# A change to a kernel

A Trainium2 kernel in raw Bass. Each change is traced through the code before it is run; then its result is given, and at the end why.

## The inputs

From the reference program:

~~~python
kernel_name = 'mk_seq_preln_d1_jaxref_r8_30298d'
_drawn_inputs = setup_inputs
def setup_inputs(seed: int=0):
    np.random.seed(seed)
    _w = jnp.asarray
    def _L0_attn_setup():
        import jax, jax.numpy as jnp
        import numpy as np
        D_MODEL = 128
        N_HEADS = 16
        D_HEAD = D_MODEL // N_HEADS
        B, L = (2, 256)
        key = jax.random.key(seed)
        ks = jax.random.split(key, 9)
        s = 1.0 / np.sqrt(D_MODEL)
        inp = {'x': jax.random.normal(ks[0], (B, L, D_MODEL), dtype=jnp.float32)}
        for i, name in enumerate(['wq', 'wk', 'wv', 'wo']):
            inp[name + '_w'] = jax.random.normal(ks[1 + 2 * i], (D_MODEL, D_MODEL), dtype=jnp.float32) * s
            inp[name + '_b'] = jax.random.normal(ks[2 + 2 * i], (D_MODEL,), dtype=jnp.float32) * 0.01
        return inp
    _L0_attn_in = _L0_attn_setup()
    def _L0_ffn_setup():
        import jax, jax.numpy as jnp
        import numpy as np
        NUM_EXPERTS = 8
        TOP_K = 2
        key = jax.random.key(seed)
        ks = jax.random.split(key, 6)
        B, S, D, H, E = (4, 128, 128, 256, NUM_EXPERTS)
        x = jax.random.normal(ks[0], (B, S, D), dtype=jnp.float32)
        Wg = jax.random.normal(ks[1], (D, E), dtype=jnp.float32) * 0.02
        W1 = jax.random.normal(ks[2], (E, D, H), dtype=jnp.float32) * 0.02
        b1 = jax.random.normal(ks[3], (E, H), dtype=jnp.float32) * 0.02
        W2 = jax.random.normal(ks[4], (E, H, D), dtype=jnp.float32) * 0.02
        b2 = jax.random.normal(ks[5], (E, D), dtype=jnp.float32) * 0.02
        return {'x': x, 'Wg': Wg, 'W1': W1, 'b1': b1, 'W2': W2, 'b2': b2}
    _L0_ffn_in = _L0_ffn_setup()
    _d = {'L0_attn_x': _L0_attn_in['x'], 'L0_attn_wq_w': _L0_attn_in['wq_w'], 'L0_attn_wq_b': _L0_attn_in['wq_b'], 'L0_attn_wk_w': _L0_attn_in['wk_w'], 'L0_attn_wk_b': _L0_attn_in['wk_b'], 'L0_attn_wv_w': _L0_attn_in['wv_w'], 'L0_attn_wv_b': _L0_attn_in['wv_b'], 'L0_attn_wo_w': _L0_attn_in['wo_w'], 'L0_attn_wo_b': _L0_attn_in['wo_b'], 'L0_ffn_Wg': _L0_ffn_in['Wg'], 'L0_ffn_W1': _L0_ffn_in['W1'], 'L0_ffn_b1': _L0_ffn_in['b1'], 'L0_ffn_W2': _L0_ffn_in['W2'], 'L0_ffn_b2': _L0_ffn_in['b2']}
    _x0 = _d['L0_attn_x']
    _d['L0_attn_x'] = jax.random.normal(jax.random.fold_in(jax.random.key(seed), 1), (8, 512, 128), dtype=_x0.dtype)
    del _x0
    return _d
def setup_inputs(seed=0):
    import zlib
    import numpy as np
    out = dict(_drawn_inputs(seed))
    spreads = {}
    factors = {'L0_attn_wq_b': 5.877,
     'L0_attn_wk_b': 8.0,
     'L0_attn_wv_b': 8.0,
     'L0_attn_wo_b': 200.0,
     'L0_ffn_Wg': 21.42,
     'L0_ffn_W1': 24.238,
     'L0_ffn_b1': 178.831,
     'L0_ffn_W2': 8.0,
     'L0_ffn_b2': 200.0}
    for name, (base, spread) in spreads.items():
        noise = np.random.default_rng([zlib.crc32(name.encode()), seed]).standard_normal(out[name].shape)
        drawn = base * np.exp(spread * noise) if base else spread * noise
        out[name] = jnp.asarray(drawn.astype(out[name].dtype))
    for name, factor in factors.items():
        out[name] = (out[name] * factor).astype(out[name].dtype)
    return out
~~~

## The kernel

This version passes the check below. Parts that the changes do not touch are left out, as marked.

~~~python
from contextlib import ExitStack
import concourse.bass as bass
from concourse import mybir
ALU = mybir.AluOpType
ACT = mybir.ActivationFunctionType
AX_X = mybir.AxisListType.X
F32 = mybir.dt.float32
BF16 = mybir.dt.bfloat16
I32 = mybir.dt.int32
U32 = mybir.dt.uint32
P = 128
HEADS = 16
DH = P // HEADS
EPS = 1e-5
def wait(eng, sem, value, most=None):
    if isinstance(value, int):
        value = value if most is None else min(value, most)
        if value <= 0:
            return
    eng.wait_ge(sem, value)
def tile_slots(stages, n_tiles):
    lags = [lag for lag, _ in stages]
    for s in range(min(lags), n_tiles + max(lags)):
        for lag, stage in stages:
            if 0 <= s - lag < n_tiles:
                stage(s - lag)
def preln_linear_attention_moe(nc, x, w_qkv, b_qkv, w_o, b_o, w_gate, w1, b1, w2, b2, out):
    B, L, D = x.shape
    E, _, H = w1.shape
    T = L // P
    N = B * T
    TOKENS = N * P
    HC = H // P
    OUTER = D * DH
    K = 2
    ROW = D + 2
    REGION = TOKENS + P
    PAD_BLOCK = E * REGION
    NOWHERE = K * TOKENS
    G = 16
    W = 4
    READ = 8
    STATE_AFTER = 7
    BLOCKS = (K * TOKENS + E * (P - 1)) // P
    EARLY = 5
    FIRST = (K * EARLY * L - E * (P - 1)) // P
    FIRST -= FIRST % READ
    REST = BLOCKS - FIRST
    STEPS = 2
    RING = 4
    OUTER_RING = 4
    QKV_RING = 3 * T
    AHEAD = [range(0, T), range(T, 2 * T), range(2 * T, N)]
    assert D == P and T == 4 and H == HC * P
    with ExitStack() as ctx:
        def sb(name, shape, dt=F32):
            return ctx.enter_context(nc.sbuf_tensor(name, shape, dt))
        def sem(name):
            return ctx.enter_context(nc.semaphore(name))
        dispatched = nc.dram_tensor("dispatched", [PAD_BLOCK + P, ROW], F32, kind="Internal").ap()
        returned = nc.dram_tensor("returned", [K * TOKENS, D], F32, kind="Internal").ap()
        ident = sb("ident", [P, P])
        causal = sb("causal", [P, P])
        earlier = sb("earlier", [P, P], BF16)
        ones = sb("ones", [P, P], BF16)
        headmask = sb("headmask", [P, P])
        expert_no = sb("expert_no", [P, E])
        region_of = sb("region_of", [1, E])
        region_h = sb("region_h", [P, E], BF16)
        block_no = sb("block_no", [1, BLOCKS])
        block_row = sb("block_row", [1, BLOCKS])
        padding = sb("padding", [P, ROW])
        wqkv_sb = sb("wqkv_sb", [P, 3 * D])
        bias_bc = sb("bias_bc", [P, 4 * D])
        bias_high = sb("bias_high", [P, 4 * D], BF16)
        bias_rest = sb("bias_rest", [P, 4 * D])
        bias_middle = sb("bias_middle", [P, 4 * D], BF16)
        bias_parts = sb("bias_parts", [P, 4 * D], BF16)
        wo_sb = sb("wo_sb", [P, D])
        wg_sb = sb("wg_sb", [P, E])
        w1_sb = sb("w1_sb", [P, E * H])
        b1_col = sb("b1_col", [P, E * HC])
        w2_sb = sb("w2_sb", [P, HC, E * D])
        b2_bc = sb("b2_bc", [P, E * D])
        b2_high = sb("b2_high", [P, E * D], BF16)
        b2_middle = sb("b2_middle", [P, E * D], BF16)
        b2_parts = sb("b2_parts", [P, E * D], BF16)
        x_sb = sb("x_sb", [P, N * D])
        eps = sb("eps", [P, 1])
        first_log = sb("first_log", [P, 1])
        log1 = sb("log1", [P, N])
        log2 = sb("log2", [P, N])
        stats = sb("stats", [P, N, 6])
        mv = sb("mv", [P, N, 2])
        norm = sb("norm", [P, N, 2])
        back = sb("back", [P, N * K * D])
        xn = sb("xn", [P, RING, D])
        xnT = sb("xnT", [P, RING, P])
        qT = sb("qT", [P, T, P])
        qkv = sb("qkv", [P, QKV_RING, 3 * D])
        outer = back[:, 0:OUTER_RING * OUTER].rearrange("p (r f) -> p r f", r=OUTER_RING)
# ... lines 102 to 148 left out
        ps = ctx.enter_context(nc.psum_tensor("ps", [P, 8, 512], F32))
# ... lines 150 to 174 left out
        prod_done, o_done, oT_mm, oT_done = sem("prod_done"), sem("o_done"), sem("oT_mm"), sem("oT_done")
        att_mm, x2_done = sem("att_mm"), sem("x2_done")
        mean2_done, spread2_done, log2_done, rstd2_done, norm2_done = (
            sem("mean2_done"), sem("spread2_done"), sem("log2_done"), sem("rstd2_done"), sem("norm2_done"))
# ... lines 179 to 194 left out
        def tile(g):
            return x_sb[:, g * P:(g + 1) * P]
        def states(g):
            return (T - 1) * (g // T) + g % T if g >= 0 else 0
        def returns(t):
            return (BLOCKS - t - 1) // G + 1
        def batches(g):
            return (g + 1) // T if g >= 0 else 0
        def heads(ap):
            return ap.rearrange("p (h a) -> p h a", h=HEADS)
        def bcast(ap):
            return ap.partition_broadcast(P)
# ... lines 207 to 209 left out
        N_FILLS = 6
        N_CONSTS = 8
        block = ctx.enter_context(nc.Block())
        def apart(eng):
            eng.sem_inc(passed, 1)
        def read(engine, numbers, most):
            return nc.values_load_multi_w_load_instructions(
                numbers, engines=[engine], min_val=0, max_val=most,
                skip_runtime_bounds_check_because="the table's steps bound them")[1]
        def block_step(stages, k):
            for lag, stage in stages:
                if 0 <= k - lag < BLOCKS:
                    stage(k - lag)
        def numbers(table, n):
            part, at = (0, n) if n < FIRST else (1, n - FIRST)
            last = min(at + READ, (FIRST, REST)[part])
            return part, table[part][0:1, at:last]
        @block.sync
        def _(sp):
            def load_x(b):
                return sp.dma_start(x_sb[:, b * T * D:(b + 1) * T * D].rearrange("p (t d) -> p t d", t=T), x_t[b])
# ... lines 231 to 247 left out
            def load_block(n):
# ... lines 249 to 256 left out
                if n == 0:
                    sp.wait_ge(dispatch_first, 16 * K * T * EARLY)
                if n == FIRST:
                    sp.wait_ge(pads_done, 16 * (E + 1))
                    sp.wait_ge(dispatch_rest, 16 * K * (N - T * EARLY))
                wait(sp, return_done[n % G], 16 * (n // G))
                sp.dma_start(xt[:, n % G, :], dispatched[bass.ds(row_of[n], P), :]).then_inc(xt_in[n % G], 16)
# ... lines 264 to 272 left out
        def _(pool):
# ... lines 274 to 295 left out
            def outer_product(g):
                if g % 2:
                    return
                wait(pool, qkv_done, g + 1)
                wait(pool, run_done, g + 1 - OUTER_RING)
                k = heads(qkv[:, g % QKV_RING, D:2 * D]).unsqueeze(2).to_broadcast([P, HEADS, DH, DH])
                v = heads(qkv[:, g % QKV_RING, 2 * D:3 * D]).unsqueeze(3).to_broadcast([P, HEADS, DH, DH])
                pool.tensor_tensor(outer[:, g % OUTER_RING, :].rearrange("p (h b a) -> p h b a", h=HEADS, b=DH), k, v,
                                   ALU.mult).then_inc(outer_pool, 1)
                if g == 0:
                    pool.iota(padding[:, D:ROW].bitcast(I32), pattern=[[0, ROW - D]], base=NOWHERE, channel_multiplier=0).then_inc(consts, 1)
                    pool.iota(block_no[:, :], pattern=[[1, BLOCKS]], base=0, channel_multiplier=0,
                              allow_small_or_imprecise_dtypes=True).then_inc(consts, 1)
                    pool.iota(block_row[:, :], pattern=[[P, BLOCKS]], base=0, channel_multiplier=0,
                              allow_small_or_imprecise_dtypes=True).then_inc(consts, 1)
                    pool.memset(one_row[:, :], 1.0).then_inc(consts, 1)
            def dispatch(g):
                wait(pool, slot_done, batches(g - g % T + T - 1))
                wait(pool, rows_done, g + 1)
                wait(pool, chosen_done, g + 1)
                apart(pool)
                for k in range(K):
                    pool.indirect_dma_start(
                        out=dispatched[:, :], out_offset=bass.IndirectOffsetOnAxis(ap=slot[:, g * K + k:g * K + k + 1], axis=0),
                        in_=rows[:, g, k, :], in_offset=None).then_inc(dispatch_first if g < T * EARLY else dispatch_rest, 16)
            def b2_split(g):
                if g == 3:
                    pool.wait_ge(b2_in, 16)
                    pool.memset(b2_parts[:, :], 0.0).then_inc(b2_step, 1)
                    pool.tensor_copy(b2_high[:, :], b2_bc[:, :]).then_inc(b2_step, 1)
                elif g == 5:
                    pool.wait_ge(b2_step, 2)
                    pool.tensor_tensor(b2_bc[:, :], b2_bc[:, :], b2_high[:, :], ALU.subtract).then_inc(b2_step, 1)
                elif g == 7:
                    pool.wait_ge(b2_step, 3)
                    pool.tensor_copy(b2_middle[:, :], b2_bc[:, :]).then_inc(b2_step, 1)
                elif g == 9:
                    pool.wait_ge(b2_step, 4)
                    pool.wait_ge(outer_pool, 5)
                    pool.tensor_copy(b2_parts[0:1, :], b2_high[0:1, :]).then_inc(b2_done, 1)
                    pool.wait_ge(b2_done, 1)
                    pool.tensor_copy(b2_parts[32:33, :], b2_middle[32:33, :]).then_inc(b2_done, 1)
                    pool.wait_ge(b2_done, 2)
                    pool.tensor_tensor(b2_parts[64:65, :], b2_bc[64:65, :], b2_middle[64:65, :], ALU.subtract).then_inc(b2_done, 1)
                    pool.wait_ge(b2_done, 3)
            def send_back(n):
                wait(pool, y_done, n + 1)
                apart(pool)
                pool.indirect_dma_start(
                    out=returned[:, :], out_offset=bass.IndirectOffsetOnAxis(ap=xt[:, n % G, D:D + 1].bitcast(I32), axis=0),
                    in_=y_sb[:, n % G, :], in_offset=None,
                    bounds_check=K * TOKENS - 1, oob_is_err=False).then_inc(return_done[n % G], 16)
            sent = 0
            for s in range(N + 16):
                if s >= 16:
                    dispatch(s - 16)
                if s < N:
                    outer_product(s)
                    b2_split(s)
                more = 2 if s == T * (EARLY + 1) + 15 else 1 if s >= T * (EARLY + 1) + 16 else 0
                for _ in range(more):
                    send_back(sent)
                    sent += 1
            for n in range(sent, BLOCKS):
                send_back(n)
        @block.scalar
        def _(act):
            act.wait_ge(bias_step, 1)
            for part in range(3):
                act.dma_start(bias_bc[32 * part:32 * part + 1, 0:3 * D], b_qkv.rearrange("(one n) -> one n", one=1)).then_inc(bias_in, 16)
                act.dma_start(bias_bc[32 * part:32 * part + 1, 3 * D:4 * D], b_o.rearrange("(one n) -> one n", one=1)).then_inc(bias_in, 16)
            act.wait_ge(eps_done, 1)
            act.preload_act_table_set("natural_log_exp_and_others")
            act.activation(first_log[:, :], eps[:, :], ACT.Ln).then_inc(first_done, 1)
            def deviation1(n):
                own = AHEAD[n]
                act.wait_ge(stats_done, own.stop)
                act.activation(log1[:, own.start:own.stop], mv[:, own.start:own.stop, 1], ACT.Ln, bias=eps[:, 0:1]).then_inc(log1_done, 1)
                act.wait_ge(log1_done, n + 1)
                act.activation(norm[:, own.start:own.stop, 0], log1[:, own.start:own.stop], ACT.Exp, scale=-0.5).then_inc(rstd_done, 1)
            def deviations_ahead(g):
                if g == 0 or g == 3:
                    deviation1(1 if g == 0 else 2)
            def mean2_out(g):
                wait(act, x2_done, g + 1)
                act.activation(unread[:, 0, :], tile(g), ACT.Identity, scale=-1.0 / D,
                               accum_out=mean2[:, g:g + 1]).then_inc(mean2_done, 1)
            def spread2_out(g):
                wait(act, mean2_done, g + 1)
                act.activation(unread[:, 1, :], tile(g), ACT.Square, bias=mean2[:, g:g + 1],
                               accum_out=spread2[:, g:g + 1]).then_inc(spread2_done, 1)
            def variance_log2(g):
                wait(act, spread2_done, g + 1)
                act.activation(log2[:, g:g + 1], spread2[:, g:g + 1], ACT.Ln, bias=eps[:, 0:1], scale=1.0 / D).then_inc(log2_done, 1)
            def scale2_out(g):
                wait(act, log2_done, g + 1)
                act.activation(norm2[:, g, 0:1], log2[:, g:g + 1], ACT.Exp, scale=-0.5).then_inc(rstd2_done, 1)
            def shift2_out(g):
                wait(act, rstd2_done, g + 1)
                act.activation(norm2[:, g, 1:2], mean2[:, g:g + 1], ACT.Identity, scale=norm2[:, g, 0:1]).then_inc(norm2_done, 1)
            def chosen(g):
                if g % T < T - 1:
                    return
                b = g // T
                wait(act, ids_done, 1)
                wait(act, grec_done, b + 1)
                for u in range(T):
                    act.activation(rows[:, g + 1 - T + u, :, D + 1], top[:, u, 0:K], ACT.Identity,
                                   scale=grec[:, u:u + 1]).then_inc(chosen_done, 1)
            def normalize(g):
                wait(act, norm_done, 1 + (g >= AHEAD[1].start) + (g >= AHEAD[2].start))
                wait(act, T1_done, g + 1 - RING)
                act.activation(xn[:, g % RING, :], tile(g), ACT.Identity, bias=norm[:, g, 1:2],
                               scale=norm[:, g, 0:1]).then_inc(xn_done, 1)
            def xnT_out(g):
                wait(act, T1_done, g + 1)
                wait(act, qkv_mm, g + 1 - RING)
                act.activation(xnT[:, g % RING, :], ps_T1, ACT.Identity).then_inc(xnT_done, 1)
            def qkv_out(g):
                old = g - QKV_RING
                wait(act, qkv_mm, g + 1)
                wait(act, outer_pool, old // 2 + 1)
                wait(act, outer_dve, (old + 1) // 2)
                wait(act, prod_done, old + 1)
                wait(act, kv_done, states(old - old % T + T - 1))
                act.activation(qkv[:, g % QKV_RING, :], ps_qkv, ACT.Identity).then_inc(qkv_done, 1)
            def exponentials(g):
                if g % T < T - 1:
                    return
                wait(act, shift_done, batches(g))
                wait(act, topi_done, g + 1 - T)
                wait(act, gsum_done, batches(g) - 1)
                act.activation(expd[:, :, :], shifted[:, :, :], ACT.Exp).then_inc(exp_done, 1)
            def rows_out(g):
                wait(act, norm2_done, g + 1)
                wait(act, x2_done, g + 1)
                act.activation(rows[:, g, :, 0:D], tile(g).unsqueeze(1).to_broadcast([P, K, D]), ACT.Identity,
                               bias=norm2[:, g, 1:2], scale=norm2[:, g, 0:1]).then_inc(rows_done, 1)
            def qT_out(g):
                if g % T == 0:
                    return
                wait(act, qT_mm, states(g))
                wait(act, oT_mm, g + 1 - T)
                act.activation(qT[:, g % T, :], ps_qT, ACT.Identity).then_inc(qT_done, 1)
            def oT_out(g):
                wait(act, oT_mm, g + 1)
                wait(act, att_mm, g + 1 - RING)
                act.activation(oT[:, g % RING, :], ps_oT, ACT.Identity).then_inc(oT_done, 1)
            def xn2T_out(g):
                wait(act, T2_done, g + 1)
                wait(act, lg_mm, g + 1 - RING)
                act.activation(xn2T[:, g % RING, :], ps_T2, ACT.Identity).then_inc(xn2T_done, 1)
            bias_at = {}
            def bias_registers(n):
                if n % READ == 0:
                    part, at = numbers(b1_at, n)
                    act.wait_ge(table_done[part], 3)
                    bias_at.update(enumerate(read(mybir.EngineType.Activation, at, (E - 1) * HC), n))
            def xT_out(n):
                wait(act, TX_done, n + 1)
                wait(act, h_mm, n + 1 - W)
                act.activation(xT[:, n % W, :], ps_x, ACT.Identity).then_inc(xT_done, 1)
            def hT_out(n):
                wait(act, h_mm, n + 1)
                wait(act, y_mm, n + 1 - W)
                if n == 0:
                    act.wait_ge(w_ffn, (2 + HC) * 16)
                for c in range(HC):
                    act.activation(hT[:, n % W, c, :], ps_h[n % 2][:, c * P:(c + 1) * P], ACT.Relu,
                                   bias=b1_col[:, bass.ds(bias_at[n] + c, 1)]).then_inc(hT_done, 1)
            block_stages = [(1, xT_out), (3, hT_out), (-3, bias_registers)]
            tile_stages = [(10, mean2_out), (12, exponentials), (10, spread2_out), (0, qkv_out), (10, variance_log2), (11, xn2T_out), (10, scale2_out),
                           (-1, xnT_out), (10, shift2_out), (6, qT_out), (10, rows_out), (-2, normalize), (7, oT_out), (13, chosen),
                           (-2, deviations_ahead)]
            deviation1(0)
            k = -3
            for s in range(-2, N + 13):
                for lag, stage in tile_stages:
                    if 0 <= s - lag < N:
                        stage(s - lag)
                if s >= N + 4:
                    for _ in range(STEPS):
                        block_step(block_stages, k)
                        k += 1
            for k in range(k, BLOCKS + 3):
                block_step(block_stages, k)
            for b in range(B):
                act.wait_ge(both_added, b + 1)
                act.dma_start(out_t[b], x_sb[:, b * T * D:(b + 1) * T * D].rearrange("p (t d) -> p t d", t=T)).then_inc(stored, 16)
        @block.vector
        def _(dve):
            dve.memset(bias_bc[:, :], 0.0).then_inc(bias_step, 1)
            dve.memset(eps[:, :], EPS).then_inc(eps_done, 1)
            dve.memset(ident[:, :], 0.0).then_inc(fills, 1)
            dve.memset(causal[:, :], 1.0).then_inc(fills, 1)
            dve.memset(headmask[:, :], 1.0).then_inc(fills, 1)
            dve.memset(earlier[:, :], 1.0).then_inc(fills, 1)
            dve.memset(region_h[:, :], 0.0).then_inc(fills, 1)
            dve.memset(padding[:, :], 0.0).then_inc(fills, 1)
            dve.memset(ones[:, :], 1.0).then_inc(bias_done, 1)
            dve.memset(bias_parts[:, :], 0.0).then_inc(bias_step, 1)
            dve.memset(picked[:, 0, T, :], 0.0).then_inc(before_done, 1)
            def mean1_out(b):
                own = range(b * T, (b + 1) * T)
                dve.wait_ge(x_in[b], 16)
                for g in own:
                    dve.bn_stats(stats[:, g, :], tile(g)).then_inc(stats_raw, 1)
                for g in own:
                    dve.wait_ge(stats_raw, g + 1)
                    dve.bn_aggr(mv[:, g, :], stats[:, g, :]).then_inc(stats_done, 1)
            def scale1_out(n):
                own = AHEAD[n]
                dve.wait_ge(rstd_done, n + 1)
                dve.scalar_tensor_tensor(out=norm[:, own.start:own.stop, 1], in0=mv[:, own.start:own.stop, 0], scalar=-1.0,
                                         in1=norm[:, own.start:own.stop, 0], op0=ALU.mult, op1=ALU.mult).then_inc(norm_done, 1)
            def scales_ahead(g):
                if g == 0:
                    scale1_out(2)
            def add_residual(g):
                wait(dve, att_mm, g + 1)
                dve.tensor_tensor(tile(g), ps_att, tile(g), ALU.add).then_inc(x2_done, 1)
            def outer_product(g):
                if g % 2 == 0:
                    return
                wait(dve, qkv_done, g + 1)
                wait(dve, run_done, g + 1 - OUTER_RING)
                k = heads(qkv[:, g % QKV_RING, D:2 * D]).unsqueeze(2).to_broadcast([P, HEADS, DH, DH])
                v = heads(qkv[:, g % QKV_RING, 2 * D:3 * D]).unsqueeze(3).to_broadcast([P, HEADS, DH, DH])
                dve.tensor_tensor(outer[:, g % OUTER_RING, :].rearrange("p (h b a) -> p h b a", h=HEADS, b=DH), k, v,
                                  ALU.mult).then_inc(outer_dve, 1)
            def attend(g):
                wait(dve, run_done, g + 1)
                wait(dve, qkv_done, g + 1)
                wait(dve, o_done, g - 1)
                q = heads(qkv[:, g % QKV_RING, 0:D]).unsqueeze(2).to_broadcast([P, HEADS, DH, DH])
                run = ps_run[g % 2].rearrange("p u f -> p (u f)").rearrange("p (h b a) -> p h b a", h=HEADS, b=DH)
                dve.tensor_tensor(prod[:, g % 2, :].rearrange("p (h b a) -> p h b a", h=HEADS, b=DH), run, q,
                                  ALU.mult).then_inc(prod_done, 1)
            def state_out(g):
                if g % T == 0:
                    return
                wait(dve, kv_done, states(g))
                wait(dve, oT_mm, g + 1 - T)
                dve.tensor_tensor(state[:, g % T, :], ps_state, headmask[:, :], ALU.mult).then_inc(state_done, 1)
            def attend_sum(g):
                wait(dve, prod_done, g + 1)
                wait(dve, oT_mm, g + 1 - RING)
                dve.tensor_reduce(o_sb[:, g % RING, :], prod[:, g % 2, :].rearrange("p (f a) -> p f a", a=DH),
                                  AX_X, ALU.add).then_inc(o_done, 1)
            def over_e(ap):
                return ap[:, :].unsqueeze(2).to_broadcast([P, T, E])
            def softmax_start(g):
                if g % T < T - 1:
                    return
                wait(dve, lg_mm, g + 1)
                dve.tensor_reduce(gmax[:, :], ps_lg, AX_X, ALU.max).then_inc(gmax_done, 1)
                wait(dve, gmax_done, batches(g))
                dve.tensor_tensor(shifted[:, :, :], ps_lg, over_e(gmax), ALU.subtract).then_inc(shift_done, 1)
            def softmax_end(g):
# ... lines 555 to 575 left out
                wait(dve, pick_done, b + 1)
                with nc.allow_low_precision("zero or one is exact in bfloat16"):
                    dve.tensor_reduce(picked[:, b, 0:T, :], pick[:, :, :, :].rearrange("p t k e -> p t e k"),
                                      AX_X, ALU.add).then_inc(picked_done, 1)
# ... lines 580 to 584 left out
            def places(g):
                if g % T < T - 1:
                    return
                b = g // T
                wait(dve, place_mm, b + 1)
                dve.tensor_tensor(place_of[:, :, :, :], pick[:, :, :, :], ps_place.unsqueeze(2).to_broadcast([P, T, K, E]),
                                  ALU.mult).then_inc(placeof_done, 1)
                wait(dve, placeof_done, b + 1)
                with nc.allow_low_precision("a single term of each sum is not zero"):
                    dve.tensor_reduce(slot[:, b * T * K:(b + 1) * T * K].rearrange("p (t k) -> p t k", t=T), place_of[:, :, :, :],
                                      AX_X, ALU.add).then_inc(slot_done, 1)
# ... lines 596 to 615 left out
            def step(ins):
                nonlocal steps
                steps += 1
                ins.then_inc(table_step, 1)
                dve.wait_ge(table_step, steps)
            def experts_of(i):
                dve.tensor_scalar(w1_at[i][:, :], expert_f[i][:, :], float(E - 1), float(H), ALU.min, ALU.mult).then_inc(table_done[i], 1)
                dve.tensor_scalar(b1_at[i][:, :], expert_f[i][:, :], float(E - 1), float(HC), ALU.min, ALU.mult).then_inc(table_done[i], 1)
                dve.tensor_scalar(w2_at[i][:, :], expert_f[i][:, :], float(E - 1), float(D), ALU.min, ALU.mult).then_inc(table_done[i], 1)
            def blocks_of(i, m, ends):
                step(dve.tensor_tensor(past[i][:, :, :], block_no[:, 0:m].unsqueeze(2).to_broadcast([1, m, E]),
                                       ends[:, :].unsqueeze(1).to_broadcast([1, m, E]), ALU.is_ge))
                step(dve.tensor_reduce(expert_f[i][:, :], past[i][:, :, :], AX_X, ALU.add))
                experts_of(i)
                step(dve.tensor_tensor(skipped[i][:, :, :], past[i][:, :, :], jump[i][:, :].unsqueeze(1).to_broadcast([1, m, E]),
                                       ALU.mult))
                step(dve.tensor_reduce(row_f[i][:, :], skipped[i][:, :, :], AX_X, ALU.add))
            def count_first():
                dve.wait_ge(cnt_mm, 1)
                dve.tensor_copy(cnt_i[:, :], ps_cnt).then_inc(cnt_read, 1)
            def first_table():
                dve.wait_ge(consts, N_CONSTS)
                dve.wait_ge(cnt_read, 1)
                step(dve.tensor_scalar(cnt_i[:, :], cnt_i[:, :], P.bit_length() - 1, None, ALU.arith_shift_right))
                step(dve.tensor_copy(n_full[:, :], cnt_i[:, :]))
                step(dve.tensor_tensor_scan(end_full[:, :], one_row[:, :], n_full[:, :], 0.0, ALU.mult, ALU.add))
                step(dve.tensor_scalar(jump[0][:, :], n_full[:, :], -float(P), float(REGION), ALU.mult, ALU.add))
                blocks_of(0, FIRST, end_full)
                step(dve.tensor_tensor(row_f[0][:, :], row_f[0][:, :], block_row[:, 0:FIRST], ALU.add))
                dve.tensor_scalar(row_at[0][:, :], row_f[0][:, :], float(PAD_BLOCK), None, ALU.min).then_inc(table_done[0], 1)
            def left_by_first():
                step(dve.memset(end_first[:, 0:1], 0.0))
                step(dve.memset(in_first[:, E:E + 1], 0.0))
                step(dve.tensor_scalar(end_first[:, 1:E + 1], end_full[:, :], float(FIRST), None, ALU.min))
                step(dve.tensor_tensor(in_first[:, 0:E], end_first[:, 1:E + 1], end_first[:, 0:E], ALU.subtract))
                step(dve.tensor_tensor(ahead[:, :], in_first[:, 1:E + 1], in_first[:, 0:E], ALU.subtract))
                step(dve.tensor_scalar(ahead[:, :], ahead[:, :], float(P), float(REGION), ALU.mult, ALU.add))
                step(dve.tensor_scalar(first_base[:, :], in_first[:, 0:1], float(P), None, ALU.mult))
            def rest_table():
                dve.wait_ge(cnt_mm, 2)
                dve.tensor_tensor(end_row[:, :], ps_cnt, region_of[0:1, :], ALU.add).then_inc(end_row_done, 1)
                step(dve.tensor_scalar(cnt_i[:, :], ps_cnt, float(P - 1), None, ALU.add))
                step(dve.tensor_scalar(cnt_i[:, :], cnt_i[:, :], P.bit_length() - 1, None, ALU.arith_shift_right))
                step(dve.tensor_copy(n_blocks[:, :], cnt_i[:, :]))
                step(dve.tensor_tensor(n_rest[:, :], n_blocks[:, :], in_first[:, 0:E], ALU.subtract))
                step(dve.tensor_tensor_scan(end_rest[:, :], one_row[:, :], n_rest[:, :], 0.0, ALU.mult, ALU.add))
                step(dve.scalar_tensor_tensor(out=jump[1][:, :], in0=n_rest[:, :], scalar=-float(P), in1=ahead[:, :],
                                              op0=ALU.mult, op1=ALU.add))
                blocks_of(1, REST, end_rest)
                step(dve.scalar_tensor_tensor(out=row_f[1][:, :], in0=row_f[1][:, :], scalar=first_base[:, 0:1], in1=block_row[:, 0:REST],
                                              op0=ALU.add, op1=ALU.add))
                dve.tensor_scalar(row_at[1][:, :], row_f[1][:, :], float(PAD_BLOCK), None, ALU.min).then_inc(table_done[1], 1)
            w1_from = {}
            def registers(n):
                if n % READ == 0:
                    part, at = numbers(w1_at, n)
                    dve.wait_ge(table_done[part], 3)
                    w1_from.update(enumerate(read(mybir.EngineType.DVE, at, (E - 1) * H), n))
            def w1_out(n):
                if n == 0:
                    dve.wait_ge(w_ffn, (2 + HC) * 16)
                wait(dve, h_mm, n + 1 - W)
                dve.tensor_copy(w1_of[:, n % W, :], w1_sb[:, bass.ds(w1_from[n], H)]).then_inc(w1_done, 1)
            def y_weighted(n):
                wait(dve, y_mm, n + 1)
                wait(dve, return_done[n % G], 16 * (n // G))
                dve.tensor_scalar(y_sb[:, n % G, :], ps_y, xt[:, n % G, D + 1:D + 2], None, ALU.mult).then_inc(y_done, 1)
            block_stages = [(5, y_weighted), (0, w1_out), (-3, registers)]
            tile_stages = [(5, add_residual), (9, softmax_end), (1, attend_sum), (8, softmax_start), (0, attend), (0, scales_ahead),
                           (9, places), (2, state_out), (-2, outer_product)]
            k = -3
            for s in range(-2, N + 9):
                for lag, stage in tile_stages:
                    if 0 <= s - lag < N:
                        stage(s - lag)
                    if s == N and stage is add_residual:
                        count_first()
                if s == N:
                    first_table()
                elif s == N + 3:
                    left_by_first()
                if s > N:
                    for _ in range(STEPS):
                        block_step(block_stages, k)
                        k += 1
            for _ in range(2 * STEPS):
                block_step(block_stages, k)
                k += 1
            rest_table()
            for k in range(k, BLOCKS + 5):
                block_step(block_stages, k)
            for b in range(B):
                x2_b = x_sb[:, b * T * D:(b + 1) * T * D].rearrange("p (t d) -> p t d", t=T)
                y_b = back[:, b * T * K * D:(b + 1) * T * K * D].rearrange("p (t k d) -> p t k d", t=T, k=K)
                dve.wait_ge(back_in[b], 16)
                dve.tensor_tensor(x2_b, x2_b, y_b[:, :, 0, :], ALU.add).then_inc(first_added, 1)
                dve.wait_ge(first_added, b + 1)
                dve.tensor_tensor(x2_b, x2_b, y_b[:, :, 1, :], ALU.add).then_inc(both_added, 1)
        @block.tensor
        def _(pe):
            def transpose1(g):
                wait(pe, xn_done, g + 1)
                wait(pe, xnT_done, g)
                wait(pe, oT_done, g - 8)
                pe.transpose(ps_T1, xn[:, g % RING, :], ident[:, :]).then_inc(T1_done, 1)
            def project(g):
                wait(pe, xnT_done, g + 1)
                wait(pe, qkv_done, g)
                wait(pe, shift_done, batches(g - 12))
                pe.matmul(ps_qkv, xnT[:, g % RING, :], wqkv_sb[:, :], start=True, stop=False)
                wait(pe, bias_done, 4)
                pe.matmul(ps_qkv, ones[:, :], bias_parts[:, 0:3 * D], start=False, stop=True).then_inc(qkv_mm, 1)
            def q_transposed(g):
                if g % T == 0:
                    return
                wait(pe, qkv_done, g + 1)
                wait(pe, xnT_done, g + 7, N)
                wait(pe, qT_done, states(g) - 1)
                wait(pe, xn2T_done, g - 5)
                pe.transpose(ps_qT, qkv[:, g % QKV_RING, 0:D], ident[:, :]).then_inc(qT_mm, 1)
            def sum_state(g):
                if g % T == 0:
                    return
                u = g - 1
                if g == 1:
                    pe.wait_ge(expert_done, 1)
                wait(pe, qkv_done, g)
                wait(pe, state_done, states(g) - 1)
                pe.matmul(ps_state, qkv[:, u % QKV_RING, D:2 * D], qkv[:, u % QKV_RING, 2 * D:3 * D],
                          start=(u % T == 0), stop=True, skip_group_check=True).then_inc(kv_done, 1)
            def running_sums(g):
                wait(pe, outer_dve if g % 2 else outer_pool, g // 2 + 1)
                wait(pe, prod_done, g - 1)
                if g == 0:
                    pe.wait_ge(masks_done, 1)
                for u in range(2):
                    mm = pe.matmul(ps_run[g % 2][:, u, :], causal[:, :], outer[:, g % OUTER_RING, 512 * u:512 * (u + 1)],
                                   start=True, stop=True)
                mm.then_inc(run_done, 1)
            def o_transposed(g):
                wait(pe, o_done, g + 1)
                wait(pe, oT_done, g)
                wait(pe, qT_done, states(min(g + 1, N - 1)))
                wait(pe, xn2T_done, g - 3)
                mm = pe.matmul(ps_oT, o_sb[:, g % RING, :], ident[:, :], start=True, stop=(g % T == 0))
                if g % T:
                    wait(pe, state_done, states(g))
                    mm = pe.matmul(ps_oT, state[:, g % T, :], qT[:, g % T, :], start=False, stop=True)
                mm.then_inc(oT_mm, 1)
            def project_out(g):
                wait(pe, oT_done, g + 1)
                wait(pe, x2_done, g)
                if g == N - T:
                    pe.wait_ge(cnt_read, 1)
                if g == 0:
                    pe.wait_ge(w_o_in, 16)
                pe.matmul(ps_att, oT[:, g % RING, :], wo_sb[:, :], start=True, stop=False)
                pe.matmul(ps_att, ones[:, :], bias_parts[:, 3 * D:4 * D], start=False, stop=True).then_inc(att_mm, 1)
            def transpose2(g):
                wait(pe, rows_done, g + 1)
                wait(pe, oT_done, g + 4, N)
                wait(pe, xn2T_done, g)
                pe.transpose(ps_T2, rows[:, g, 0, 0:D], ident[:, :]).then_inc(T2_done, 1)
            def gate(g):
                wait(pe, xn2T_done, g + 1)
                wait(pe, qkv_done, g + 12, N)
                wait(pe, shift_done, batches(g - 1))
                if g == 0:
                    pe.wait_ge(w_g_in, 16)
                pe.matmul(ps_lg[:, g % T, :], xn2T[:, g % RING, :], wg_sb[:, :], start=True, stop=True).then_inc(lg_mm, 1)
            def rank(g):
                if g % T < T - 1:
                    return
                b = g // T
                if b == 0:
                    pe.wait_ge(consts, 4)
                wait(pe, picked_done, b + 1)
                wait(pe, before_done, b + 1)
                wait(pe, x2_done, g + 5, N)
                wait(pe, placeof_done, b)
                pe.matmul(ps_place, earlier[:, :], picked[:, b, 0:T, :], start=True, stop=False, skip_group_check=True)
                for u in range(T - 1):
                    pe.matmul(ps_place[:, u + 1:T, :], ones[:, :],
                              picked[:, b, u, :].unsqueeze(1).to_broadcast([P, T - 1 - u, E]),
                              start=False, stop=False, skip_group_check=True)
                pe.matmul(ps_place, ones[:, :], picked[:, b, T, :].unsqueeze(1).to_broadcast([P, T, E]),
                          start=False, stop=False, skip_group_check=True)
                pe.matmul(ps_place, ones[:, :], region_h[:, :].unsqueeze(1).to_broadcast([P, T, E]),
                          start=False, stop=True, skip_group_check=True).then_inc(place_mm, 1)
            pe.wait_ge(ident_done, 1)
            pe.wait_ge(w_qkv_in, 16)
            def count(b):
                pe.wait_ge(before_done, b + 1)
                pe.wait_ge(placeof_done, b)
                pe.matmul(ps_cnt, ones[:, 0:1], picked[:, b, T, :], start=True, stop=True).then_inc(cnt_mm, 1)
            w2_from = {}
            def registers(n):
                if n % READ == 0:
                    part, at = numbers(w2_at, n)
                    pe.wait_ge(table_done[part], 3)
                    w2_from.update(enumerate(read(mybir.EngineType.PE, at, (E - 1) * D), n))
            def transpose_x(n):
                if n == 0:
                    pe.wait_ge(prod_done, N)
                pe.wait_ge(xt_in[n % G], 16 * (n // G + 1))
                wait(pe, xT_done, n)
                pe.transpose(ps_x, xt[:, n % G, 0:D], ident[:, :]).then_inc(TX_done, 1)
            def hidden(n):
                wait(pe, xT_done, n + 1)
                wait(pe, w1_done, n + 1)
                wait(pe, hT_done, HC * (n - 1))
                for c in range(HC):
                    mm = pe.matmul(ps_h[n % 2][:, c * P:(c + 1) * P], w1_of[:, n % W, c * P:(c + 1) * P], xT[:, n % W, :],
                                   start=True, stop=True)
                mm.then_inc(h_mm, 1)
            def output(n):
                if n == 0:
                    pe.wait_ge(w_ffn, (2 + HC) * 16)
                    pe.wait_ge(b2_done, 3)
                wait(pe, hT_done, HC * (n + 1))
                wait(pe, y_done, n)
                for c in range(HC):
                    pe.matmul(ps_y, hT[:, n % W, c, :], w2_sb[:, c, bass.ds(w2_from[n], D)], start=(c == 0), stop=False)
                pe.matmul(ps_y, ones[:, :], b2_parts[:, bass.ds(w2_from[n], D)], start=False, stop=True).then_inc(y_mm, 1)
            block_stages = [(2, hidden), (0, transpose_x), (4, output), (-3, registers)]
            tile_stages = [(3, running_sums), (11, gate), (5, q_transposed), (7, o_transposed), (5, sum_state), (-1, project),
                           (-2, transpose1), (10, transpose2), (7, project_out), (12, rank)]
            k = -3
            for s in range(-2, N + 12):
                if s == N + 3:
                    pe.wait_ge(x2_done, N - T)
                    count(EARLY)
                for lag, stage in tile_stages:
                    if 0 <= s - lag < N:
                        stage(s - lag)
                if s >= N + 4:
                    for _ in range(STEPS):
                        block_step(block_stages, k)
                        k += 1
            for _ in range(STEPS):
                block_step(block_stages, k)
                k += 1
            count(B)
            for k in range(k, BLOCKS + 4):
                block_step(block_stages, k)
_OUT = (8, 512, 128)
def kernel(L0_attn_x, L0_attn_wq_w, L0_attn_wq_b, L0_attn_wk_w, L0_attn_wk_b, L0_attn_wv_w, L0_attn_wv_b,
           L0_attn_wo_w, L0_attn_wo_b, L0_ffn_Wg, L0_ffn_W1, L0_ffn_b1, L0_ffn_W2, L0_ffn_b2):
    import numpy as np
    import concourse.bacc as bacc
    from concourse.bass_utils import run_bass_kernel_spmd
    arrays = {
        "x": L0_attn_x,
        "w_qkv": np.concatenate([np.asarray(w).T for w in (L0_attn_wq_w, L0_attn_wk_w, L0_attn_wv_w)], axis=1),
        "b_qkv": np.concatenate([np.asarray(b) for b in (L0_attn_wq_b, L0_attn_wk_b, L0_attn_wv_b)]),
        "w_o": np.asarray(L0_attn_wo_w).T,
        "b_o": L0_attn_wo_b,
        "w_gate": L0_ffn_Wg,
        "w1": L0_ffn_W1,
        "b1": np.asarray(L0_ffn_b1).reshape(-1, 128).T,
        "w2": L0_ffn_W2,
        "b2": np.asarray(L0_ffn_b2).reshape(-1),
    }
    arrays = {name: np.ascontiguousarray(a) for name, a in arrays.items()}
    nc = bacc.Bacc("TRN2", target_bir_lowering=False, num_devices=1)
    args = {name: nc.dram_tensor(name, a.shape, mybir.dt.from_np(a.dtype), kind="ExternalInput").ap()
            for name, a in arrays.items()}
    out = nc.dram_tensor("out", _OUT, F32, kind="ExternalOutput").ap()
    preln_linear_attention_moe(nc, out=out, **args)
    result = run_bass_kernel_spmd(nc, [arrays], core_ids=[0])
    return result.results[0]["out"]
~~~

## The check

Each version is built for the chip and then run in the instruction-level simulator with its race detector on. The run must end, and the outputs must be finite and agree with the reference within bounds. A version can fail by a data race, a semaphore race, a deadlock, NaN or inf, wrong values, a read of memory that it has not written, or a refusal by the build. The simulator fills memory that was never written with NaN and refuses most reads of bytes that still belong to an earlier tile. The race detector takes semaphore waits and drains, with what follows from them, as order. Queue order serves between TensorE's matmuls and transposes, except in the row-tile case below; on another engine it does not order a compute instruction's write after an earlier compute instruction's read, whatever the distance. It also counts as data races, when nothing orders them, two engines on one PSUM bank and 32-partition quadrant, reads included; two matmuls from different row tiles of one tiling mode into one bank and quadrant; and two Pool instructions in which different Q7 cores both read or both write the same 16 partitions, the cores being counted from each operand's start partition. A wait on an engine's compute instruction covers its earlier compute instructions. Most reads of SBUF or PSUM bytes last written under another tensor's name are refused, padding included.

## Change 1, to the kernel above

~~~diff
--- before.py
+++ after.py
@@ -46,7 +46,9 @@
     FIRST = (K * EARLY * L - E * (P - 1)) // P
     FIRST -= FIRST % READ
     REST = BLOCKS - FIRST
-    STEPS = 2
+    STEPS = 3
+    FIRST_COUNT = N
+    BLOCKS_FROM = N + 4
     RING = 4
     OUTER_RING = 4
     QKV_RING = 3 * T
@@ -352,7 +354,8 @@
                 if s < N:
                     outer_product(s)
                     b2_split(s)
-                more = 2 if s == T * (EARLY + 1) + 15 else 1 if s >= T * (EARLY + 1) + 16 else 0
+                batch_after = T * (EARLY + 1) + 15
+                more = 2 if batch_after <= s <= batch_after + T else 1 if s > batch_after else 0
                 for _ in range(more):
                     send_back(sent)
                     sent += 1
@@ -468,12 +471,15 @@
                            (-1, xnT_out), (10, shift2_out), (6, qT_out), (10, rows_out), (-2, normalize), (7, oT_out), (13, chosen),
                            (-2, deviations_ahead)]
             deviation1(0)
-            k = -3
+            k = 0
             for s in range(-2, N + 13):
                 for lag, stage in tile_stages:
                     if 0 <= s - lag < N:
                         stage(s - lag)
-                if s >= N + 4:
+                if s == BLOCKS_FROM - 1:
+                    for before in (-3, -2, -1):
+                        block_step(block_stages, before)
+                if s >= BLOCKS_FROM:
                     for _ in range(STEPS):
                         block_step(block_stages, k)
                         k += 1
@@ -683,18 +689,21 @@
             block_stages = [(5, y_weighted), (0, w1_out), (-3, registers)]
             tile_stages = [(5, add_residual), (9, softmax_end), (1, attend_sum), (8, softmax_start), (0, attend), (0, scales_ahead),
                            (9, places), (2, state_out), (-2, outer_product)]
-            k = -3
+            k = 0
             for s in range(-2, N + 9):
                 for lag, stage in tile_stages:
                     if 0 <= s - lag < N:
                         stage(s - lag)
-                    if s == N and stage is add_residual:
+                    if s == FIRST_COUNT - 3 and stage is add_residual:
                         count_first()
-                if s == N:
+                if s == FIRST_COUNT - 2:
                     first_table()
                 elif s == N + 3:
                     left_by_first()
-                if s > N:
+                if s == BLOCKS_FROM - 4:
+                    for before in (-3, -2, -1):
+                        block_step(block_stages, before)
+                if s > BLOCKS_FROM - 4:
                     for _ in range(STEPS):
                         block_step(block_stages, k)
                         k += 1
@@ -765,7 +774,7 @@
             def project_out(g):
                 wait(pe, oT_done, g + 1)
                 wait(pe, x2_done, g)
-                if g == N - T:
+                if g == FIRST_COUNT - 7:
                     pe.wait_ge(cnt_read, 1)
                 if g == 0:
                     pe.wait_ge(w_o_in, 16)
@@ -840,15 +849,18 @@
             block_stages = [(2, hidden), (0, transpose_x), (4, output), (-3, registers)]
             tile_stages = [(3, running_sums), (11, gate), (5, q_transposed), (7, o_transposed), (5, sum_state), (-1, project),
                            (-2, transpose1), (10, transpose2), (7, project_out), (12, rank)]
-            k = -3
+            k = 0
             for s in range(-2, N + 12):
-                if s == N + 3:
-                    pe.wait_ge(x2_done, N - T)
+                if s == FIRST_COUNT:
+                    pe.wait_ge(x2_done, FIRST_COUNT - 7)
                     count(EARLY)
                 for lag, stage in tile_stages:
                     if 0 <= s - lag < N:
                         stage(s - lag)
-                if s >= N + 4:
+                if s == BLOCKS_FROM - 1:
+                    for before in (-3, -2, -1):
+                        block_step(block_stages, before)
+                if s >= BLOCKS_FROM:
                     for _ in range(STEPS):
                         block_step(block_stages, k)
                         k += 1
~~~

### Trace

1. The hunks in order.
 - Constants: `STEPS` goes from 2 to 3; `FIRST_COUNT = N` = 32 and `BLOCKS_FROM = N + 4` = 36 are new.
 - Pool: `more` is 2 for s = 39..43, then 1. It touches the order of `send_back` against `dispatch`, `y_done` and `return_done`.
 - Scalar: `k` starts at 0; block steps -3..-1 run at s = 35 and three per slot from s = 36. It touches `bias_at`, `xT`, `hT`.
 - Vector: `count_first` moves to s = 29 and `first_table` to s = 30. Steps -3..-1 run at s = 32, and three per slot from s = 33. `range(2 * STEPS)` is now 6. It touches `table_done`, `w1_from`, `w1_of`, `y_sb`.
 - Tensor, `project_out`: the wait on `cnt_read` moves from g = 28 to g = 25.
 - Tensor, loop: `count(EARLY)` moves from s = 35 to s = 32 behind `x2_done` 25; steps -3..-1 run at s = 35, three per slot from s = 36, and `range(STEPS)` is 3.

2. Constants. N = 32, K*TOKENS = 8192, E*(P-1) = 1016, so BLOCKS = 9208 // 128 = 71. FIRST = (2*5*512 - 1016) // 128 = 4104 // 128 = 32; 32 % READ = 0, so FIRST = 32 and REST = 39. Blocks 0..31 use table 0 and blocks 32..70 use table 1.

3. Does the earlier count meet its data? PE s = 32 runs `pe.wait_ge(x2_done, 25)`, then `count(5)`, which waits `before_done` 6 and `placeof_done` 5. `placeof_done` 5 comes from `places(19)` at DVE s = 28, which needs `rank(19)` at PE s = 31. `x2_done` 25 comes from `add_residual(24)` at DVE s = 29, fed by `project_out(24)` at PE s = 31. DVE then runs `count_first` in the same slot s = 29, straight after `add_residual`, and waits `cnt_mm` 1. No cycle forms: PE needs nothing of DVE past that `add_residual`. The increment behind `before_done` 6 lies in the partly omitted `softmax_end`; its printed part belongs to batch 4 at s = 28.

4. Does a projection overwrite the count? `project_out(25)` is the first one after the count at s = 32, and it carries `pe.wait_ge(cnt_read, 1)`. The previous one, g = 24, has been read once `x2_done` is 25. Those two waits close the move.

5. `first_table` at DVE s = 30 waits `consts` 8 and `cnt_read` 1, then raises `table_done[0]` to 4. The first `registers(0)` on DVE is step k = -3 at s = 32, later in the queue. PE and ACT read their tables behind `wait_ge(table_done[part], 3)`. `left_by_first` at s = 35 changes only names used by `rest_table`.

6. Can the faster blocks deadlock inside the tile slots? DVE does k = 0..2 at s = 33, PE and ACT do k = 0..2 at s = 36: an offset of three slots.
 - DVE s = 34 holds `y_weighted(0)` (k = 5), needing `output(0)` at PE k = 4, s = 37. PE before that needs `x2_done` 30 for `project_out(30)`, given by `add_residual(29)` at the start of DVE s = 34.
 - DVE s = 35, `softmax_start(27)` needs `gate(27)` at PE s = 38. The last `output` of PE s = 37 is `output(1)`, needing `y_done` 1, already given at k = 5.
 - DVE s = 36, `places(27)` needs `rank(27)` at PE s = 39. PE s = 38 ends with `output(4)`, needing `y_done` 4 from `y_weighted(3)` at DVE k = 8, s = 35.
 - DVE s = 40, `places(31)` needs `rank(31)` at PE s = 43. PE s = 42 ends with `output(16)`, needing `y_done` 16 from k = 20, s = 39.
 Each wait points to a step already issued.

7. Does the Pool order starve the ring of 16? At s = 39 it sends blocks 0 and 1, by s = 43 blocks 0..9, before `dispatch(28)` at s = 44 waits `slot_done` 8. Block 9 needs `y_done` 10, from DVE k = 14 at s = 37. PE up to s = 42 transposes blocks up to 20, whose slot needs the return of block 4. Ten returns are enough. After `places(31)` the dispatches and returns go on.

8. How far does DVE go before `rest_table`? `range(-2, N + 9)` ends at s = 40. Slots with `s > BLOCKS_FROM - 4` are s = 33..40, eight of them, so 24 steps: k = 0..23. Then `for _ in range(2 * STEPS)` adds six: k = 24..29. Only afterwards stands `rest_table()`.
 Before the change the same span was k = -3..12 and then 13..16, so the furthest register load was for n = 19.

9. Question: does a step up to k = 29 already need table 1? `block_stages` holds `(-3, registers)`, and `block_step` calls `stage(k - lag)`, that is `registers(k + 3)`. At k = 29 it is `registers(32)`. 32 % 8 = 0, so it loads: `numbers(w1_at, 32)` tests `n < FIRST`, 32 < 32, false, giving part 1. DVE then executes `dve.wait_ge(table_done[1], 3)`.
 The printed increments of `table_done[1]` are in `experts_of(1)` (three) and on `row_at[1]`, both inside `rest_table`, which DVE issues after this wait. The Trainium skill's architecture page gives each engine its own instruction stream and program counter, so the later instructions cannot overtake the wait. DVE waits on itself.

10. Check that k = 29 is reached. It first runs `y_weighted(24)` and `w1_out(29)`. `output(24)` is PE k = 28. PE runs k = 0..23 in s = 36..43 and 24..26 after, with `registers(29)` the last stage call there and no load. `count(8)` needs only `before_done` and `placeof_done` from batch 7, both before DVE's extra steps; then k = 27, 28 follow. PE's own `registers(32)` is at k = 29, after `output(24)`. ACT likewise loads table 1 at k = 29, after `hT_out(25)` at k = 28. So DVE reaches the wait.

11. PE and ACT also stop at their k = 29 on `table_done[1]`, and SP's load of block 32 needs the same table's rows. No printed instruction on another engine raises that semaphore.

12. Weighing. The moved count, the denser slots and the Pool order close on their waits. The DVE self-wait at k = 29 is certain on every schedule and independent of data: one step too many precedes `rest_table`. No race or bad value was found earlier on the way. The forecast is a hang.

Verdict before the run: it deadlocks (chance of passing: 3 in 100).

### Result

The version deadlocked.

~~~text
DeadlockException: Deadlock detected!
simulate(): machine quiescent with 5 timeline(s) still parked — deadlock:
  Core 0: DVE waits for an instruction of its own.
  Core 0: DVE is stuck at I-5148 (TensorLoad, kernel.py:218): rest_table_done (Sem178) is 0 and must be >= 3. DVE I-5175 (TensorScalarPtr, kernel.py:628) would add 1, but comes 10 instructions after this wait, on the same engine; 3 more instructions would add to it.
  Core 0: PL is stuck at I-1254 (EventSemaphore, just before kernel.py:346): y_done (Sem204) is 25 and must be >= 26. DVE I-5187 (TensorScalarPtr, kernel.py:688) would add 1, but comes 18 instructions after I-5148, where DVE is stuck; 45 more instructions would add to it.
  Core 0: SP is stuck at I-329 (TensorLoad, kernel.py:218): end_row_done (Sem175) is 0 and must be >= 1. DVE I-5158 (TensorTensor, kernel.py:662) would add 1, but comes 1 instruction after I-5148, where DVE is stuck.
  Core 0: ACT is stuck at I-3120 (TensorLoad, kernel.py:218): rest_table_done (Sem178) is 0 and must be >= 3. DVE I-5175 (TensorScalarPtr, kernel.py:628) would add 1, but comes 10 instructions after I-5148, where DVE is stuck; 3 more instructions would add to it.
  Core 0: PE is stuck at I-7758 (TensorLoad, kernel.py:218): rest_table_done (Sem178) is 0 and must be >= 3. DVE I-5175 (TensorScalarPtr, kernel.py:628) would add 1, but comes 10 instructions after I-5148, where DVE is stuck; 3 more instructions would add to it.
~~~

## Trying a fix

Steps 8 to 10 found this fault: the message's DVE wait I-5148, on `rest_table_done` 0 against 3, is the load of `registers(32)` at k = 29, and I-5175 belongs to the later `rest_table()`. The repair must end DVE's steps before `rest_table()` between k = 26 and k = 28.

~~~diff
--- before.py
+++ after.py
@@ -708,5 +708,5 @@
                         block_step(block_stages, k)
                         k += 1
-            for _ in range(2 * STEPS):
+            for _ in range(2 * STEPS - 1):
                 block_step(block_stages, k)
                 k += 1
~~~

Five steps run k = 24..28, so `registers(32)` follows `rest_table()`. The table waits for `cnt_mm` 2, which PE raises after k = 26; `output(22)` there needs `y_done` 22, already issued by DVE at k = 26. PE and ACT can then pass their own waits at k = 29, and SP gets `end_row_done`. The remaining risk is an order in the left-out SP lines that the deadlock hid; it looks unlikely. Chance of passing: 88 in 100.

The patched version passed the check.

The run confirms that ending Vector's steps at k = 28 cures the fault (not run on a chip). It moves one of the six block steps of that loop, k = 29, behind `rest_table()`; the slot loop's steps stay ahead of it. The cause's "must end" has k = 26 as its lower bound only while Tensor's `count(B)` stays after its own k = 26. `2 * STEPS - 1` is not derived from `FIRST`: with a larger `STEPS`, that line and the slot loop above it would need a new bound.

## Why change 1 failed

A wait whose increments all stand later in the same engine's queue can never be met. The rule comes from the code and the message. Before the change only k up to 16 ran ahead of `rest_table`, so no load of table 1 came first.

A chip would hang too (not run): the Trainium skill's architecture page gives each engine one instruction stream, and its hang page lists unsatisfiable semaphore waits as a cause of hangs.

The trace in hindsight. Step 9 decided it, and steps 8 and 10 supply the count and show that the wait is reached; `y_done` 25 in the message, raised by `y_weighted(24)` at k = 29, confirms the latter.

Two steps hold a false statement. Step 8 says "the furthest register load was for n = 19". `registers(19)` was the furthest call, but 19 % 8 = 3, so it loads nothing; the last load there was for n = 16. Step 5 says that `left_by_first` changes only names used by `rest_table`, but it also writes `end_first`, which `rest_table` does not read; nothing turned on it.

The deadlock already showed that the moved count and the Pool order of steps 3, 4, 6 and 7 did not block earlier. The patched version passed with both kept, so they bring no race or wrong value in the check either. Step 3 leaned on `softmax_end`, partly left out, for `before_done`. The message shows SP held on `end_row_done`, which `rest_table()` also raises; that does not contradict step 11.

To carry over. When a change raises how many pipeline steps an engine issues before it builds a table, compute the furthest look-ahead index of the last such step. Check that it does not reach the first entry whose load waits on that table.
